# A full three-phase graph-attention, residual and layer-norm kernel: weight preparation, a dense node pass, and a software-pipelined edge pass with a carry row, under hand-placed semaphores

A Trainium2 kernel in raw Bass, reviewed for correctness before it was run.

## The reference

~~~python
import numpy as np
import jax
import jax.numpy as jnp
def _softmax(x, axis=-1):
    return jax.nn.softmax(x, axis=axis)
def _gelu(x):
    return jax.nn.gelu(x, approximate=True)
def _silu(x):
    return jax.nn.silu(x)
def _sigmoid(x):
    return jax.nn.sigmoid(x)
def _layernorm(x, axis=-1, eps=1e-05):
    m = jnp.mean(x, axis=axis, keepdims=True)
    v = jnp.var(x, axis=axis, keepdims=True)
    return (x - m) / jnp.sqrt(v + eps)
def _scatter_add(tgt, idx, src, axis=0):
    return tgt.at[idx].add(src)
def _segment_sum(src, seg, n):
    return jax.ops.segment_sum(src, seg, n)
kernel_name = 'mk_gnn_resnorm_d1_gnn_r32_aa9f8e'
def setup_inputs(seed: int=0):
    np.random.seed(seed)
    _w = jnp.asarray
    def _rec_inputs():
        import jax
        import jax.numpy as jnp
        _gk = jax.random.key(seed)
        x = -0.0001394 + 0.9999 * jax.random.normal(jax.random.fold_in(_gk, 1), (50000, 768), jnp.float32)
        src = jax.random.randint(jax.random.fold_in(_gk, 2), (25000,), 0, 50000, jnp.int32)
        dst = jnp.minimum((50000 * jax.random.uniform(jax.random.fold_in(_gk, 3), (25000,)) ** 2.0).astype(jnp.int32), 49999)
        _o = jnp.argsort(dst, stable=True)
        src = src[_o]
        dst = dst[_o]
        return (x, src, dst)
    x, src, dst = _rec_inputs()
    def _L0_gnn_setup():
        import jax, jax.numpy as jnp
        import numpy as np
        N = 50000
        E = 250000
        H = 12
        D = 64
        NEG_SLOPE = 0.2
        key = jax.random.key(seed)
        k1, k2, k3, k4, k5, k6, k7 = jax.random.split(key, 7)
        h = jax.random.normal(k1, (N, H * D), dtype=jnp.float32)
        src = jnp.concatenate([jnp.arange(N, dtype=jnp.int32), jax.random.randint(k2, (E - N,), 0, N, dtype=jnp.int32)])
        dst = jnp.concatenate([jnp.arange(N, dtype=jnp.int32), jax.random.randint(k3, (E - N,), 0, N, dtype=jnp.int32)])
        xav = 1.414 / np.sqrt(D)
        W_fc = jax.random.normal(k4, (D, D), dtype=jnp.float32) * xav
        attn_l = jax.random.normal(k5, (H, D), dtype=jnp.float32) * 0.15
        attn_r = jax.random.normal(k6, (H, D), dtype=jnp.float32) * 0.15
        W_res = jax.random.normal(k7, (D, D), dtype=jnp.float32) * xav
        return {'h': h, 'W_fc': W_fc, 'attn_l': attn_l, 'attn_r': attn_r, 'W_res': W_res, 'src': src, 'dst': dst}
    _L0_gnn_all = _L0_gnn_setup()
    _L0_gnn_in = {k: v for k, v in _L0_gnn_all.items() if k in ('W_fc', 'attn_l', 'attn_r', 'W_res')}
    del _L0_gnn_all
    return {'x': x, 'src': src, 'dst': dst, 'L0_gnn_W_fc': _L0_gnn_in['W_fc'], 'L0_gnn_attn_l': _L0_gnn_in['attn_l'], 'L0_gnn_attn_r': _L0_gnn_in['attn_r'], 'L0_gnn_W_res': _L0_gnn_in['W_res']}
def reference(x, src, dst, L0_gnn_W_fc, L0_gnn_attn_l, L0_gnn_attn_r, L0_gnn_W_res):
    import jax
    import jax.numpy as jnp
    def _L0_gnn_ref(h, W_fc, attn_l, attn_r, W_res, src, dst):
        import jax, jax.numpy as jnp
        import numpy as np
        N = 50000
        E = 250000
        H = 12
        D = 64
        NEG_SLOPE = 0.2
        n = h.shape[0]
        hh = h.reshape(n, H, D)
        ft = jnp.einsum('nhd,ed->nhe', hh, W_fc)
        a1 = jnp.einsum('nhd,hd->nh', ft, attn_l)
        a2 = jnp.einsum('nhd,hd->nh', ft, attn_r)
        e = jax.nn.leaky_relu(a1[src] + a2[dst], negative_slope=NEG_SLOPE)
        m = jax.ops.segment_max(e, dst, num_segments=n)
        ee = jnp.exp(e - m[dst])
        denom = jax.ops.segment_sum(ee, dst, num_segments=n)
        alpha = ee / denom[dst]
        agg = jax.ops.segment_sum(alpha[:, :, None] * ft[src], dst, num_segments=n)
        res = jnp.einsum('nhd,ed->nhe', hh, W_res)
        return jax.nn.relu((res + agg).reshape(n, H * D))
    x = _layernorm(x + _L0_gnn_ref(x, L0_gnn_W_fc, L0_gnn_attn_l, L0_gnn_attn_r, L0_gnn_W_res, src, dst), axis=-1)
    return x
_drawn_inputs = setup_inputs
def setup_inputs(seed=0):
    import zlib
    import numpy as np
    out = dict(_drawn_inputs(seed))
    spreads = {}
    factors = {}
    for name, (base, spread) in spreads.items():
        noise = np.random.default_rng([zlib.crc32(name.encode()), seed]).standard_normal(out[name].shape)
        drawn = base * np.exp(spread * noise) if base else spread * noise
        out[name] = jnp.asarray(drawn.astype(out[name].dtype))
    for name, factor in factors.items():
        out[name] = (out[name] * factor).astype(out[name].dtype)
    return out
~~~

## The kernel

A first version; none has passed the check yet.

The node pass projects every row, stores the per-head attention terms in a DRAM table, and writes the layer-normed answer that a node without incoming edges would have. The edge pass walks the edges, sorted by destination, in blocks of 127 plus one carry row. It takes segment maxima with two scans, sums weighted source rows with an equality-matrix matmul, applies `W_fc` after aggregation, and scatters finished rows over the first answer. All engines run skewed by a block and are tied together by counted semaphores over ring buffers.

~~~python
from contextlib import ExitStack
import concourse.bass as bass
from concourse import mybir
H, D = 12, 64
F = H * D
P = 128
C = F // P
PAIR = 2 * D + 4
EB = P - 1
EPS = 1e-5
SLOPE = 0.2
BIG = 1 << 20
APART = 1.0e33
LOWEST = -2.0e38
def gnn_program(nc, x, W_fc, attn_l, attn_r, W_res, cols, rows, out):
    fp32, i32 = mybir.dt.float32, mybir.dt.int32
    ALU, ACT = mybir.AluOpType, mybir.ActivationFunctionType
    N = x.shape[0]
    NBLK = cols.shape[1]
    G = 2 * P
    NG = -(-N // G)
    LAST0 = N - G
    FRESH = (NG - 1) * G - LAST0
    S = 4
    table = nc.dram_tensor("attention_terms", [N, 4 * C], fp32).ap()
    ctx = ExitStack()
    with ctx:
        def sb(name, shape, dt=fp32):
            return ctx.enter_context(nc.sbuf_tensor(name, shape, dt))
        def sem(name):
            return ctx.enter_context(nc.semaphore(name))
        def wait(eng, s, value):
            if not (isinstance(value, int) and value <= 0):
                eng.wait_ge(s, value)
        def hold(eng, s, value):
            if not (isinstance(value, int) and value <= 0):
                eng.wait_ge(s, value)
                eng.sem_inc(held, 1)
        psum = ctx.enter_context(nc.psum_tensor("psum", [P, 8 * 512], fp32))
        ident = sb("ident", [P, P])
        wtmp = sb("wtmp", [D, 3, D])
        attn_rows = sb("attn_rows", [H, 2, D])
        attn_cols = sb("attn_cols", [D, 2, H])
        w_node = sb("w_node", [P, C, PAIR])
        w_agg = sb("w_agg", [P, P])
        half = sb("half", [P, 1])
        zero1 = sb("zero1", [P, 1])
        held = sem("held")
        s_const, s_w, s_attn = sem("s_const"), sem("s_w"), sem("s_attn")
        s_attn_t, s_attn_c, s_wt, s_wset, s_u, s_uc = (sem(n) for n in
            ("s_attn_t", "s_attn_c", "s_wt", "s_wset", "s_u", "s_uc"))
        with nc.Block() as block:
            @block.sync
            def _(sp):
                for m, w in enumerate((W_fc, W_res, W_fc)):
                    sp.dma_start(wtmp[:, m, :], w).then_inc(s_w, 16)
                for m, a in enumerate((attn_l, attn_r)):
                    sp.dma_start(attn_rows[:, m, :], a).then_inc(s_attn, 16)
            @block.gpsimd
            def _(pool):
                nc.gpsimd.memset(ident[:], 0.0).then_inc(s_const, 1)
                nc.gpsimd.memset(half[:], -0.5).then_inc(s_const, 1)
                nc.gpsimd.memset(zero1[:], 0.0).then_inc(s_const, 1)
                nc.gpsimd.memset(w_node[:], 0.0).then_inc(s_const, 1)
                nc.gpsimd.memset(w_agg[:], 0.0).then_inc(s_const, 1)
                pool.wait_ge(s_const, 5)
                nc.gpsimd.affine_select(out=ident[:], in_=ident[:], compare_op=ALU.not_equal, fill=1.0, base=0,
                                        pattern=[[-1, P]], channel_multiplier=1).then_inc(s_const, 1)
            fc_res = psum[:, 0:D]
            res_fc = psum[:, 512:512 + D]
            aT = psum[0:D, 1024:1024 + 2 * H]
            ups = psum[:, 1536:1536 + 2 * H]
            @block.tensor
            def _(pe):
                pe.wait_ge(s_const, 6)
                pe.wait_ge(s_attn, 32)
                pe.wait_ge(s_w, 48)
                for m in range(2):
                    last = nc.tensor.transpose(aT[:, m * H:(m + 1) * H], attn_rows[:, m, :], ident[0:H, 0:H])
                last.then_inc(s_attn_t, 1)
                nc.tensor.transpose(fc_res, wtmp[:, 0:2, :].rearrange("e m d -> e (m d)"), ident[0:D, 0:D])
                nc.tensor.transpose(res_fc, wtmp[:, 1:3, :].rearrange("e m d -> e (m d)"), ident[0:D, 0:D]
                                    ).then_inc(s_wt, 1)
                pe.wait_ge(s_attn_c, 1)
                nc.tensor.matmul(ups[0:D, :], wtmp[0:D, 0, :], attn_cols[:, :, :].rearrange("p m h -> p (m h)"),
                                 start=True, stop=True)
                nc.tensor.matmul(ups[D:P, :], wtmp[0:D, 0, :], attn_cols[:, :, :].rearrange("p m h -> p (m h)"),
                                 start=True, stop=True).then_inc(s_u, 1)
            @block.vector
            def _(dve):
                dve.wait_ge(s_attn_t, 1)
                nc.vector.tensor_copy(attn_cols[:, :, :].rearrange("p m h -> p (m h)"), aT).then_inc(s_attn_c, 1)
                dve.wait_ge(s_wt, 1)
                dve.wait_ge(s_const, 6)
                nc.vector.tensor_copy(w_agg[0:D, 0:D], fc_res[0:D, :]).then_inc(s_wset, 1)
                nc.vector.tensor_copy(w_agg[D:P, D:P], res_fc[D:P, :]).then_inc(s_wset, 1)
                for c in range(C):
                    nc.vector.tensor_copy(w_node[0:D, c, 0:D], res_fc[0:D, :]).then_inc(s_wset, 1)
                    nc.vector.tensor_copy(w_node[D:P, c, D:2 * D], fc_res[D:P, :]).then_inc(s_wset, 1)
                dve.wait_ge(s_u, 1)
                for c in range(C):
                    for m in range(2):
                        for i in range(2):
                            nc.vector.tensor_copy(w_node[i * D:(i + 1) * D, c, 2 * D + 2 * (1 - m) + i:2 * D + 2 * (1 - m) + i + 1],
                                                  ups[i * D:(i + 1) * D, m * H + 2 * c + i:m * H + 2 * c + i + 1]
                                                  ).then_inc(s_uc, 1)
        with ExitStack() as phase:
            def buf(name, shape, dt=fp32):
                return phase.enter_context(nc.sbuf_tensor(name, shape, dt))
            xin = buf("xin", [P, S, 2, F])
            res = buf("res", [P, S, 2, F])
            terms = buf("terms", [P, S, 2, 4 * C])
            xT = buf("xT", [P, 2, F])
            junk = buf("junk", [P, 2, F])
            part = buf("part", [P, S, 2, 2])
            negmean = buf("negmean", [P, S, 2, 1])
            ssq = buf("ssq", [P, S, 2, 1])
            var = buf("var", [P, S, 2, 1])
            rstd = buf("rstd", [P, S, 2, 1])
            loaded = [sem(f"loaded{s}") for s in range(S)]
            stored = [sem(f"stored{s}") for s in range(S)]
            xT_ready, xT_copied, proj_ready, proj_used, terms_used = (sem(n) for n in
                ("xT_ready", "xT_copied", "proj_ready", "proj_used", "terms_used"))
            mean_ready, ssq_ready, var_ready, rstd_ready, out_ready = (sem(n) for n in
                ("mean_ready", "ssq_ready", "var_ready", "rstd_ready", "out_ready"))
            def xT_ps(t):
                return psum[:, (t % 2) * 1024:(t % 2) * 1024 + F]
            def proj_ps(t):
                at = 2048 + (t % 2) * 1024
                return psum[:, at:at + 1024].rearrange("p (b w) -> p b w", b=2)[:, :, 0:3 * PAIR].rearrange(
                    "p b (c w) -> p b c w", w=PAIR)
            def laps(eng, step, flush=None):
                full = (NG - 1) // S
                for s in range(S):
                    step(0, s)
                with eng.Fori(1, full) as lap:
                    for s in range(S):
                        step(lap, s)
                for s in range(NG - full * S):
                    step(full, s)
                if flush:
                    flush()
            def first_row(lap, s):
                return LAST0 if isinstance(lap, int) and S * lap + s == NG - 1 else lap * (S * G) + s * G
            def dram_rows(t, lap, s, n):
                return t[bass.ds(first_row(lap, s), G), :].rearrange("(p j) f -> p j f", j=2) if not isinstance(
                    lap, int) else t[first_row(lap, s):first_row(lap, s) + G, :].rearrange("(p j) f -> p j f", j=2)
            with nc.Block() as block:
                @block.sync
                def _(sp):
                    def step(lap, s):
                        wait(sp, proj_used, 2 * S * (lap - 1) + 2 * (s + 1))
                        sp.dma_start(xin[:, s], dram_rows(x, lap, s, F)).then_inc(loaded[s], 16)
                    laps(sp, step)
                @block.tensor
                def _(pe):
                    def project(lap, s, j):
                        t = 2 * s + j
                        wait(pe, xT_copied, 2 * S * lap + t + 1)
                        wait(pe, proj_used, 2 * S * lap + t - 1)
                        wait(pe, terms_used, 2 * S * lap + t - 1)
                        ps = proj_ps(t)
                        for c in range(C):
                            last = nc.tensor.matmul(ps[:, c // 3, c % 3, :], xT[:, t % 2, c * P:(c + 1) * P],
                                                    w_node[:, c, :], start=True, stop=True)
                        last.then_inc(proj_ready, 1)
                    def step(lap, s):
                        for j in range(2):
                            t = 2 * s + j
                            if j == 0:
                                pe.wait_ge(loaded[s], 16 * lap + 16)
                            wait(pe, xT_copied, 2 * S * lap + t - 1)
                            for c in range(C):
                                last = nc.tensor.transpose(xT_ps(t)[:, c * P:(c + 1) * P],
                                                           xin[:, s, j, c * P:(c + 1) * P], ident[:])
                            last.then_inc(xT_ready, 1)
                            if j:
                                project(lap, s, 0)
                            elif s:
                                project(lap, s - 1, 1)
                            elif not isinstance(lap, int) or lap:
                                project(lap - 1, S - 1, 1)
                    laps(pe, step, lambda: project((NG - 1) // S, (NG - 1) % S, 1))
                @block.scalar
                def _(act):
                    def square(lap, s, j):
                        t = 2 * s + j
                        act.wait_ge(mean_ready, 2 * S * lap + t + 1)
                        wait(act, ssq_ready, 2 * S * lap + t - 1)
                        nc.scalar.activation(junk[:, j, :], res[:, s, j, :], ACT.Square, bias=negmean[:, s, j, :],
                                             accum_out=ssq[:, s, j, :]).then_inc(ssq_ready, 1)
                    def step(lap, s):
                        for j in range(2):
                            t = 2 * s + j
                            act.wait_ge(xT_ready, 2 * S * lap + t + 1)
                            wait(act, proj_ready, 2 * S * lap + t - 1)
                            nc.scalar.copy(xT[:, t % 2, :], xT_ps(t)).then_inc(xT_copied, 1)
                            if j == 0 and (s or not isinstance(lap, int) or lap):
                                before = (lap, s - 1) if s else (lap - 1, S - 1)
                                square(*before, 0)
                                square(*before, 1)
                    def flush():
                        lap, s = (NG - 1) // S, (NG - 1) % S
                        square(lap, s, 0)
                        square(lap, s, 1)
                    laps(act, step, flush)
                @block.vector
                def _(dve):
                    def step(lap, s):
                        for j in range(2):
                            t = 2 * s + j
                            dve.wait_ge(proj_ready, 2 * S * lap + t + 1)
                            if j == 0:
                                wait(dve, stored[s], 32 * lap)
                            ps = proj_ps(t)
                            nc.vector.tensor_copy(terms[:, s, j, :].rearrange("p (b c w) -> p b c w", b=2, c=3),
                                                  ps[:, :, :, 2 * D:PAIR]).then_inc(terms_used, 1)
                            for b in range(2):
                                cut = slice(b * (F // 2), (b + 1) * (F // 2))
                                last = nc.vector.scalar_tensor_tensor(
                                    out=res[:, s, j, cut].rearrange("p (c w) -> p c w", c=3),
                                    in0=ps[:, b, :, 0:2 * D], scalar=0.0,
                                    in1=xin[:, s, j, cut].rearrange("p (c w) -> p c w", c=3),
                                    op0=ALU.max, op1=ALU.add, accum_out=part[:, s, j, b:b + 1])
                            last.then_inc(proj_used, 1)
                        if s or not isinstance(lap, int) or lap:
                            normalise(*((lap, s - 1) if s else (lap - 1, S - 1)))
                    def normalise(lap, s):
                        dve.wait_ge(rstd_ready, 2 * S * lap + 2 * s + 2)
                        for j in range(2):
                            nc.vector.tensor_scalar(res[:, s, j, :], res[:, s, j, :], negmean[:, s, j, :],
                                                    rstd[:, s, j, :], ALU.add, ALU.mult).then_inc(out_ready, 1)
                    laps(dve, step, lambda: normalise((NG - 1) // S, (NG - 1) % S))
                @block.gpsimd
                def _(pool):
                    def finish(lap, s):
                        hold(pool, ssq_ready, 2 * S * lap + 2 * s + 2)
                        nc.gpsimd.tensor_scalar(var[:, s], ssq[:, s], 1.0 / F, EPS, ALU.mult, ALU.add
                                                ).then_inc(var_ready, 1)
                        hold(pool, var_ready, S * lap + s + 1)
                        nc.gpsimd.tensor_tensor(rstd[:, s, :, 0], var[:, s, :, 0], half[:].to_broadcast([P, 2]),
                                                ALU.pow).then_inc(rstd_ready, 2)
                    def store(lap, s):
                        is_last = isinstance(lap, int) and S * lap + s == NG - 1
                        p0 = FRESH // 2 if is_last else 0
                        hold(pool, out_ready, 2 * S * lap + 2 * s + 2)
                        pool.dma_start(dram_rows(out, lap, s, F)[p0:P], res[p0:P, s]).then_inc(stored[s], 16)
                        pool.dma_start(dram_rows(table, lap, s, 4 * C)[p0:P], terms[p0:P, s]).then_inc(stored[s], 16)
                    def step(lap, s):
                        for j in range(2):
                            t = 2 * s + j
                            hold(pool, proj_used, 2 * S * lap + t + 1)
                            nc.gpsimd.tensor_scalar(negmean[:, s, j, :], part[:, s, j, 0:1], part[:, s, j, 1:2],
                                                    -1.0 / F, ALU.add, ALU.mult).then_inc(mean_ready, 1)
                        if s or not isinstance(lap, int) or lap:
                            finish(*((lap, s - 1) if s else (lap - 1, S - 1)))
                            if s > 1 or not isinstance(lap, int) or lap:
                                store(*((lap, s - 2) if s > 1 else (lap - 1, S + s - 2)))
                    def flush():
                        lap, s = (NG - 1) // S, (NG - 1) % S
                        finish(lap, s)
                        store(*((lap, s - 1) if s else (lap - 1, S - 1)))
                        store(lap, s)
                        for i in range(S):
                            pool.wait_ge(stored[i], 32 * (-(-(NG - i) // S)))
                    laps(pool, step, flush)
        with ExitStack() as phase:
            def buf(name, shape, dt=fp32):
                return phase.enter_context(nc.sbuf_tensor(name, shape, dt))
            E1 = F + H
            all_cols = buf("all_cols", [P, NBLK, 4], i32)
            same_next = buf("same_next", [P, NBLK])
            idx = buf("idx", [P, S, 4], i32)
            out_idx = buf("out_idx", [P, S], i32)
            dst_row = buf("dst_row", [P, S, P + 1], i32)
            xs = buf("xs", [P, S, E1])
            xd = buf("xd", [P, S, F])
            src_terms = buf("src_terms", [P, S, 4 * C])
            same = buf("same", [P, 2, P])
            far = buf("far", [H, 2, P + 1])
            apart = buf("apart", [H, 2, P + 2])
            xdT = buf("xdT", [P, 2, F])
            raw = buf("raw", [P, 2, H])
            score = buf("score", [P, 2, H])
            scoreT = buf("scoreT", [H, 2, P])
            ahead = buf("ahead", [H, 2, P])
            top = buf("top", [H, 2, P])
            below = buf("below", [H, 2, P])
            weightT = buf("weightT", [H, 2, P])
            weight = buf("weight", [P, 2, H])
            y = buf("y", [P, 2, E1])
            rden = buf("rden", [P, 2, H])
            zn = buf("zn", [P, 2, F])
            znT = buf("znT", [P, 2, F])
            res2 = buf("res2", [P, S, F])
            junk2 = buf("junk2", [P, 2, F])
            part2 = buf("part2", [P, S, 2])
            negmean2 = buf("negmean2", [P, S, 1])
            ssq2 = buf("ssq2", [P, S, 1])
            var2 = buf("var2", [P, S, 1])
            rstd2 = buf("rstd2", [P, S, 1])
            def proj(b):
                at = (b % 2) * 1024
                return psum[:, at:at + 1024].rearrange("p (b w) -> p b w", b=2)[:, :, 0:3 * (2 * D + 2)].rearrange(
                    "p b (c w) -> p b c w", w=2 * D + 2)
            turned = psum[:, 2048:2048 + F]
            z = psum[:, 3072:3072 + E1]
            scoreT_ps = psum[0:H, 2048 + F:2048 + F + P]
            weight_ps = psum[:, 2048 + F + P:2048 + F + P + H]
            (cols_in, sidx_a, sidx_set, cleared, ones_set) = (sem(n) for n in
                ("cols_in", "sidx_a", "sidx_set", "cleared", "ones_set"))
            rows_in, xs_in, xd_in, terms_in, out_done = ([sem(f"{n}{s}") for s in range(S)] for n in
                ("rows_in", "xs_in", "xd_in", "terms_in", "out_done"))
            (idx_set, same_set, far_set, apart_set, raw_set, score_set, max_carried, ahead_set, top_set, below_set,
             y_set, den_set, zn_set, res_set, norm_set) = (sem(n) for n in
                ("idx_set", "same_set", "far_set", "apart_set", "raw_set", "score_set", "max_carried", "ahead_set",
                 "top_set", "below_set", "y_set", "den_set", "zn_set", "res_set", "norm_set"))
            (xd_turned, resid_done, scoreT_done, weight_done, z_done, zn_turned, proj_done) = (sem(n) for n in
                ("xd_turned", "resid_done", "scoreT_done", "weight_done", "z_done", "zn_turned", "proj_done"))
            (weight_copied, xdT_copied, scoreT_copied, exp_done, sum_carried, znT_copied, ssq_set) = (sem(n) for n in
                ("weight_copied", "xdT_copied", "scoreT_copied", "exp_done", "sum_carried", "znT_copied", "ssq_set"))
            (out_idx_set, mean_set, var_set, rstd_set) = (sem(n) for n in ("out_idx_set", "mean_set", "var_set", "rstd_set"))
            class Blk:
                def __init__(self, lap, s):
                    self.lap, self.s = (lap, s) if 0 <= s < S else (lap + s // S, s % S)
                    self.n = self.s + S * self.lap
                    self.there = not isinstance(lap, int) or 0 <= self.n < NBLK
                    self.i = self.s % 2
                def uses(self, k=1):
                    return 16 * k * (self.lap + 1)
            def walk(eng, step, ahead_by=0, behind_by=0):
                def at(lap, s):
                    def blk(k=0):
                        b = Blk(lap, s + k)
                        return b if b.there else None
                    return blk
                full = (NBLK - 3) // S
                for s in range(-ahead_by, S):
                    step(at(0, s))
                with eng.Fori(1, full) as lap:
                    for s in range(S):
                        step(at(lap, s))
                for n in range(S * full, NBLK + behind_by):
                    step(at(full, n - S * full))
            with nc.Block() as block:
                @block.sync
                def _(sp):
                    sp.dma_start(all_cols[:], cols).then_inc(cols_in, 16)
                    def step(blk):
                        if b := blk():
                            hold(sp, apart_set, b.n - S + 1)
                            hold(sp, same_set, 2 * (b.n - S + 1))
                            row = rows[bass.ds(b.n, 1), :] if not isinstance(b.n, int) else rows[b.n:b.n + 1, :]
                            sp.dma_start(dst_row[:, b.s, :], row.to_broadcast([P, P + 1])).then_inc(rows_in[b.s], 16)
                    walk(sp, step)
                @block.gpsimd
                def _(pool):
                    nc.gpsimd.memset(xs[:, :, 0:F], 0.0).then_inc(cleared, 1)
                    nc.gpsimd.memset(xs[:, :, F:E1], 1.0).then_inc(cleared, 1)
                    nc.gpsimd.memset(xd[:], 0.0).then_inc(cleared, 1)
                    nc.gpsimd.memset(src_terms[:], 0.0).then_inc(cleared, 1)
                    nc.gpsimd.memset(apart[:], 0.0).then_inc(cleared, 1)
                    pool.wait_ge(cleared, 5)
                    nc.gpsimd.memset(xs[0:1, 0, F:E1], 0.0).then_inc(ones_set, 1)
                    pool.wait_ge(sidx_set, 1)
                    pool.wait_ge(ones_set, 1)
                    def load(b):
                        for used in (xd_in, terms_in, xs_in):
                            hold(pool, used[b.s], b.uses() - 16)
                        hold(pool, same_set, 2 * (b.n - S + 1))
                        col = all_cols[:, bass.ds(b.n, 1), :] if not isinstance(b.n, int) else all_cols[:, b.n:b.n + 1, :]
                        nc.gpsimd.tensor_copy(idx[:, b.s:b.s + 1, :], col).then_inc(idx_set, 1)
                        hold(pool, idx_set, b.n + 1)
                        for dest, table_, k, freed, count, done in (
                                (xd[:, b.s, :], x, 1, res_set, b.n - S + 1, xd_in),
                                (src_terms[:, b.s, :], table, 0, raw_set, b.n - S + 1, terms_in),
                                (xs[:, b.s, 0:F], x, 0, y_set, 2 * (b.n - S + 1), xs_in)):
                            if not (isinstance(count, int) and count <= 0):
                                hold(pool, freed, count)
                            nc.gpsimd.indirect_dma_start(
                                out=dest, out_offset=None, in_=table_,
                                in_offset=bass.IndirectOffsetOnAxis(ap=idx[:, b.s, k:k + 1], axis=0),
                                bounds_check=N - 1, oob_is_err=False).then_inc(done[b.s], 16)
                    def step(blk):
                        if b := blk(2):
                            load(b)
                        if b := blk(-1):
                            hold(pool, res_set, b.n + 1)
                            nc.gpsimd.tensor_scalar(negmean2[:, b.s, :], part2[:, b.s, 0:1], part2[:, b.s, 1:2],
                                                    -1.0 / F, ALU.add, ALU.mult).then_inc(mean_set, 1)
                            hold(pool, ssq_set, b.n + 1)
                            nc.gpsimd.tensor_scalar(var2[:, b.s, :], ssq2[:, b.s, :], 1.0 / F, EPS, ALU.mult, ALU.add
                                                    ).then_inc(var_set, 1)
                            hold(pool, var_set, b.n + 1)
                            nc.gpsimd.tensor_tensor(rstd2[:, b.s, :], var2[:, b.s, :], half[:], ALU.pow
                                                    ).then_inc(rstd_set, 1)
                        if b := blk(-2):
                            hold(pool, out_done[b.s], b.uses() - 16)
                            col = (all_cols[:, bass.ds(b.n, 1), 3] if not isinstance(b.n, int) else
                                   all_cols[:, b.n:b.n + 1, 3])
                            nc.gpsimd.tensor_copy(out_idx[:, b.s:b.s + 1], col).then_inc(out_idx_set, 1)
                            hold(pool, out_idx_set, b.n + 1)
                            hold(pool, norm_set, b.n + 1)
                            nc.gpsimd.indirect_dma_start(
                                out=out, out_offset=bass.IndirectOffsetOnAxis(ap=out_idx[:, b.s:b.s + 1], axis=0),
                                in_=res2[:, b.s, :], in_offset=None,
                                bounds_check=N - 1, oob_is_err=False).then_inc(out_done[b.s], 16)
                    walk(pool, step, 2, 2)
                    for s in range(S):
                        pool.wait_ge(out_done[s], 16 * (-(-(NBLK - s) // S)))
                @block.tensor
                def _(pe):
                    def step(blk):
                        if b := blk(1):
                            pe.wait_ge(xd_in[b.s], b.uses())
                            wait(pe, znT_copied, b.n - 1)
                            wait(pe, weight_copied, b.n)
                            for c in range(C):
                                last = nc.tensor.transpose(turned[:, c * P:(c + 1) * P],
                                                           xd[:, b.s, c * P:(c + 1) * P], ident[:])
                            last.then_inc(xd_turned, 1)
                        if b := blk():
                            pe.wait_ge(y_set, 2 * (b.n + 1))
                            pe.wait_ge(same_set, 2 * (b.n + 1))
                            wait(pe, zn_set, b.n)
                            wait(pe, sum_carried, b.n)
                            nc.tensor.matmul(z[:, 0:512], same[:, b.i, :], y[:, b.i, 0:512], start=True, stop=True)
                            nc.tensor.matmul(z[:, 512:E1], same[:, b.i, :], y[:, b.i, 512:E1], start=True, stop=True
                                             ).then_inc(z_done, 1)
                        if b := blk(1):
                            pe.wait_ge(xdT_copied, b.n + 1)
                            wait(pe, res_set, b.n - 1)
                            ps = proj(b.i)
                            for c in range(C):
                                last = nc.tensor.matmul(ps[:, c // 3, c % 3, :], xdT[:, b.i, c * P:(c + 1) * P],
                                                        w_node[:, c, 0:2 * D + 2], start=(c % 3 == 0), stop=(c % 3 == 2))
                            last.then_inc(resid_done, 1)
                        if b := blk():
                            pe.wait_ge(zn_set, b.n + 1)
                            if blk(1):
                                pe.wait_ge(xdT_copied, b.n + 2)
                            for c in range(C):
                                last = nc.tensor.transpose(turned[:, c * P:(c + 1) * P],
                                                           zn[:, b.i, c * P:(c + 1) * P], ident[:])
                            last.then_inc(zn_turned, 1)
                        if b := blk(1):
                            pe.wait_ge(score_set, b.n + 1)
                            if blk():
                                pe.wait_ge(znT_copied, b.n)
                            nc.tensor.transpose(scoreT_ps, score[:, b.i, :], ident[:]).then_inc(scoreT_done, 1)
                        if b := blk():
                            pe.wait_ge(znT_copied, b.n + 1)
                            ps = proj(b.i)
                            for c in range(C):
                                last = nc.tensor.matmul(ps[:, c // 3, c % 3, 0:2 * D], znT[:, b.i, c * P:(c + 1) * P],
                                                        w_agg[:], start=False, stop=(c % 3 == 2),
                                                        skip_group_check=True)
                            last.then_inc(proj_done, 1)
                        if b := blk(1):
                            hold(pe, exp_done, b.n + 1)
                            nc.tensor.transpose(weight_ps, weightT[:, b.i, :], ident[0:H, 0:H]).then_inc(weight_done, 1)
                    walk(pe, step, 1)
                @block.scalar
                def _(act):
                    def step(blk):
                        if b := blk(1):
                            act.wait_ge(xd_turned, b.n + 1)
                            wait(act, resid_done, b.n - 1)
                            nc.scalar.copy(xdT[:, b.i, :], turned).then_inc(xdT_copied, 1)
                        if b := blk():
                            act.wait_ge(z_done, b.n + 1)
                            if nxt := blk(1):
                                act.wait_ge(xs_in[nxt.s], nxt.uses())
                                nc.scalar.copy(xs[0:1, nxt.s, :], z[0:1, :]).then_inc(sum_carried, 1)
                            act.wait_ge(zn_turned, b.n + 1)
                            wait(act, proj_done, b.n - 1)
                            nc.scalar.copy(znT[:, b.i, :], turned).then_inc(znT_copied, 1)
                        if b := blk(1):
                            act.wait_ge(scoreT_done, b.n + 1)
                            wait(act, below_set, b.n - 1)
                            nc.scalar.copy(scoreT[:, b.i, 1:P], scoreT_ps[:, 1:P]).then_inc(scoreT_copied, 1)
                            act.wait_ge(below_set, b.n + 1)
                            wait(act, weight_done, b.n - 1)
                            nc.scalar.activation(weightT[:, b.i, :], below[:, b.i, :], ACT.Exp).then_inc(exp_done, 1)
                            act.wait_ge(weight_done, b.n + 1)
                            wait(act, y_set, 2 * (b.n - 1))
                            nc.scalar.copy(weight[:, b.i, :], weight_ps).then_inc(weight_copied, 1)
                        if b := blk(-1):
                            act.wait_ge(mean_set, b.n + 1)
                            wait(act, ssq_set, b.n - 1)
                            nc.scalar.activation(junk2[:, b.i, :], res2[:, b.s, :], ACT.Square,
                                                 bias=negmean2[:, b.s, :], accum_out=ssq2[:, b.s, :]
                                                 ).then_inc(ssq_set, 1)
                    walk(act, step, 1, 1)
                @block.vector
                def _(dve):
                    dve.wait_ge(cols_in, 16)
                    nc.vector.tensor_tensor(same_next[:], all_cols[:, :, 2], all_cols[:, :, 3], ALU.is_equal
                                            ).then_inc(sidx_a, 1)
                    dve.wait_ge(sidx_a, 1)
                    nc.vector.scalar_tensor_tensor(out=all_cols[:, :, 3], in0=same_next[:], scalar=float(BIG),
                                                   in1=all_cols[:, :, 1], op0=ALU.mult, op1=ALU.add
                                                   ).then_inc(sidx_set, 1)
                    dve.wait_ge(cleared, 5)
                    dve.wait_ge(ones_set, 1)
                    nc.vector.memset(top[:, 1, P - 1:P], 0.0).then_inc(ones_set, 1)
                    dve.wait_ge(ones_set, 2)
                    def step(blk):
                        if b := blk():
                            dve.wait_ge(weight_copied, b.n + 1)
                            dve.wait_ge(xs_in[b.s], b.uses())
                            wait(dve, sum_carried, b.n)
                            wait(dve, z_done, b.n - 1)
                            nc.vector.tensor_tensor(
                                y[:, b.i, 0:F].rearrange("p (h d) -> p h d", d=D),
                                xs[:, b.s, 0:F].rearrange("p (h d) -> p h d", d=D),
                                weight[:, b.i, :].unsqueeze(2).to_broadcast([P, H, D]), ALU.mult).then_inc(y_set, 1)
                            nc.vector.tensor_tensor(y[:, b.i, F:E1], xs[:, b.s, F:E1], weight[:, b.i, :], ALU.mult
                                                    ).then_inc(y_set, 1)
                        if b := blk(-1):
                            dve.wait_ge(proj_done, b.n + 1)
                            wait(dve, out_done[b.s], b.uses() - 16)
                            ps = proj(b.i)
                            for k in range(2):
                                cut = slice(k * (F // 2), (k + 1) * (F // 2))
                                last = nc.vector.scalar_tensor_tensor(
                                    out=res2[:, b.s, cut].rearrange("p (c w) -> p c w", c=3),
                                    in0=ps[:, k, :, 0:2 * D], scalar=0.0,
                                    in1=xd[:, b.s, cut].rearrange("p (c w) -> p c w", c=3),
                                    op0=ALU.max, op1=ALU.add, accum_out=part2[:, b.s, k:k + 1])
                            last.then_inc(res_set, 1)
                        if b := blk(1):
                            dve.wait_ge(rows_in[b.s], b.uses())
                            dve.wait_ge(idx_set, b.n + 1)
                            wait(dve, z_done, b.n - 1)
                            nc.vector.tensor_scalar(same[:, b.i, 1:P], dst_row[:, b.s, 1:P], idx[:, b.s, 2:3], None,
                                                    ALU.is_equal).then_inc(same_set, 1)
                            nc.vector.tensor_scalar(same[:, b.i, 0:1], dst_row[:, b.s, P - 1:P], idx[:, b.s, 2:3],
                                                    None, ALU.is_equal).then_inc(same_set, 1)
                            wait(dve, apart_set, b.n - 1)
                            nc.vector.tensor_scalar(far[:, b.i, :], dst_row[0:H, b.s, :], APART, None, ALU.mult
                                                    ).then_inc(far_set, 1)
                            dve.wait_ge(far_set, b.n + 1)
                            wait(dve, top_set, b.n - 1)
                            nc.vector.tensor_tensor(apart[:, b.i, 1:P + 1], far[:, b.i, 0:P], far[:, b.i, 1:P + 1],
                                                    ALU.subtract).then_inc(apart_set, 1)
                        if b := blk():
                            dve.wait_ge(z_done, b.n + 1)
                            if blk(1):
                                dve.wait_ge(sum_carried, b.n + 1)
                            wait(dve, zn_set, b.n - 1)
                            nc.vector.reciprocal(rden[:, b.i, :], z[:, F:E1]).then_inc(den_set, 1)
                            dve.wait_ge(den_set, b.n + 1)
                            wait(dve, zn_turned, b.n - 1)
                            nc.vector.tensor_tensor(
                                zn[:, b.i, :].rearrange("p (h d) -> p h d", d=D),
                                z[:, 0:F].rearrange("p (h d) -> p h d", d=D),
                                rden[:, b.i, :].unsqueeze(2).to_broadcast([P, H, D]), ALU.mult).then_inc(zn_set, 1)
                        if b := blk(1):
                            dve.wait_ge(resid_done, b.n + 1)
                            dve.wait_ge(terms_in[b.s], b.uses())
                            wait(dve, score_set, b.n - 1)
                            nc.vector.tensor_tensor(
                                raw[:, b.i, :].rearrange("p (a c m) -> p a c m", a=2, m=2),
                                proj(b.i)[:, :, :, 2 * D:2 * D + 2],
                                src_terms[:, b.s, :].rearrange("p (a c w) -> p a c w", a=2, w=4)[:, :, :, 2:4],
                                ALU.add).then_inc(raw_set, 1)
                            dve.wait_ge(raw_set, b.n + 1)
                            wait(dve, scoreT_done, b.n - 1)
                            nc.vector.scalar_tensor_tensor(out=score[:, b.i, :], in0=raw[:, b.i, :], scalar=SLOPE,
                                                           in1=raw[:, b.i, :], op0=ALU.mult, op1=ALU.max
                                                           ).then_inc(score_set, 1)
                            wait(dve, below_set, b.n - 1)
                            wait(dve, top_set, b.n)
                            nc.vector.tensor_copy(scoreT[:, b.i, 0:1], top[:, 1 - b.i, P - 1:P]
                                                  ).then_inc(max_carried, 1)
                            dve.wait_ge(max_carried, b.n + 1)
                            dve.wait_ge(scoreT_copied, b.n + 1)
                            dve.wait_ge(apart_set, b.n + 1)
                            nc.vector.tensor_tensor_scan(ahead[:, b.i, :], apart[:, b.i, 0:P], scoreT[:, b.i, :],
                                                         LOWEST, ALU.add, ALU.max).then_inc(ahead_set, 1)
                            dve.wait_ge(ahead_set, b.n + 1)
                            wait(dve, exp_done, b.n - 1)
                            nc.vector.tensor_tensor_scan(top[:, b.i, ::-1], apart[:, b.i, P:0:-1],
                                                         ahead[:, b.i, ::-1], LOWEST, ALU.add, ALU.max
                                                         ).then_inc(top_set, 1)
                            dve.wait_ge(top_set, b.n + 1)
                            nc.vector.tensor_tensor(below[:, b.i, :], scoreT[:, b.i, :], top[:, b.i, :], ALU.subtract
                                                    ).then_inc(below_set, 1)
                        if b := blk(-1):
                            dve.wait_ge(rstd_set, b.n + 1)
                            nc.vector.tensor_scalar(res2[:, b.s, :], res2[:, b.s, :], negmean2[:, b.s, :],
                                                    rstd2[:, b.s, :], ALU.add, ALU.mult).then_inc(norm_set, 1)
                    walk(dve, step, 1, 1)
_INS = ['x', 'L0_gnn_W_fc', 'L0_gnn_attn_l', 'L0_gnn_attn_r', 'L0_gnn_W_res']
def kernel(**inputs):
    import numpy as _np
    import concourse.bacc as _bacc
    from concourse import mybir as _mybir
    from concourse.bass_utils import run_bass_kernel_spmd as _run
    x = _np.ascontiguousarray(inputs['x'])
    src, dst = _np.asarray(inputs['src']), _np.asarray(inputs['dst'])
    n, e = x.shape[0], src.shape[0]
    blocks = -(-e // EB)
    pad = blocks * EB - e
    none = _np.full((1,), n, src.dtype)
    srcs = _np.concatenate([none, src, _np.full((pad + 1,), n, src.dtype)])
    dsts = _np.concatenate([_np.full((1,), -1, dst.dtype), dst, _np.full((pad + 1,), n, dst.dtype)])
    at = EB * _np.arange(blocks)[None, :] + _np.arange(P)[:, None]
    cols = _np.stack([srcs[at], dsts[at], dsts[at], dsts[at + 1]], axis=-1)
    cols[0, :, 0:2] = n
    cols[0, :, 3] = cols[0, :, 2]
    rows = dsts[EB * _np.arange(blocks)[:, None] + _np.arange(P + 1)[None, :]]
    nc = _bacc.Bacc("TRN2", target_bir_lowering=False, num_devices=1)
    named = {k: _np.ascontiguousarray(inputs[k]) for k in _INS}
    named['edge_cols'], named['dst_rows'] = _np.ascontiguousarray(cols), _np.ascontiguousarray(rows)
    arrays, args = {}, []
    for name, a in named.items():
        arrays[f"in_{name}_dram"] = a
        args.append(nc.dram_tensor(f"in_{name}_dram", a.shape, _mybir.dt.from_np(a.dtype), kind="ExternalInput").ap())
    args.append(nc.dram_tensor("out_0_dram", x.shape, _mybir.dt.float32, kind="ExternalOutput").ap())
    gnn_program(nc, *args)
    r = _run(nc, [arrays], core_ids=[0])
    return r.results[0]["out_0_dram"]
~~~

## The check

The check is the build for the chip, then a run in the instruction-level simulator with its race detector on. The run must end, and the outputs must be finite and agree with the reference within bounds. The ways it can end:

A. it passes
B. a data race: two accesses to the same memory (SBUF, PSUM or DRAM) that nothing orders, a PSUM bank conflict among them
C. a semaphore race: a wait that different increments can meet, or an increment or clear that is not ordered with a wait and can change what the wait sees
D. deadlock or hang: instructions wait on each other for ever, whether the build finds the cycle, the simulator stops, or the run times out
E. NaN or inf turns up in an output or on the way
F. wrong values: finite, but they differ from the reference by more than the check allows
G. a read of memory that was never written or still holds another tile's data, or an access out of bounds
H. the build refuses the kernel: no space, an operand or instruction that the hardware rules do not allow, or a check of the builder such as low-precision accumulation
I. the chip stops the program with an error

## The review, before the run

**PSUM, edge pass.** Banks 0-3 hold `proj(b)` by parity, banks 4-5 hold `turned`, and bank 5 also holds `scoreT_ps` and `weight_ps`. Banks 6-7 hold `z`.

Bank 5 is the tightest. The order within step m is:
- PE transposes xd after `wait(pe, weight_copied, b.n)` and `znT_copied`, and ACT copies it out.
- PE transposes zn after `xdT_copied, b.n + 2`, and ACT copies it out.
- PE transposes the score after `pe.wait_ge(znT_copied, b.n)`.
- PE transposes the weight after `exp_done`. That follows `below_set`, which follows `scoreT_copied`.

Every pair is ordered. In the last step (m=196) there is no next block. The `y_set` wait there already implies that the weight was copied out.

For `z`, DVE waits for `sum_carried` before it reads, so the ACT read of row 0 never meets it. PE waits for both `zn_set` and `sum_carried` before overwriting.

**Accumulation bits.** The residual uses `start=(c % 3 == 0)`, once per bank. The Trainium skill's PSUM page says such a start clears the whole bank's bits. Columns c%3=1,2 therefore overwrite and set their bits, and the later `start=False` aggregate adds. No other start touches that bank in between, because `res_set` guards its reuse.

**Counts, node pass.** NG=196 and full=48, so the laps are 0, 1..47 and 48, with four groups each.
- LAST0=49744 and FRESH=176 give p0=88. The last store covers rows 49920..49999 only.
- The final wait is 32*49=1568 per slot, which matches.
- `stored[s]` at 32*lap guards `res` and `terms`. `proj_used` guards `xin`.
- The T-1 waits match the two-deep rings `xT`, `xT_ps` and `proj_ps`.

**Counts, edge pass.** NBLK=197 and full=48. Dynamic steps run from 4 to 191, and the farthest look-ahead is block 193.
- The final `out_done` waits are 50, 49, 49 and 49 increments of 16, which is correct.
- Gathers are gated by `res_set`, `raw_set` and `y_set` of block n-4, and `idx` by `same_set`.
- The two-deep rings (`same`, `far`, `apart`, `score`, `top`, `below`, `weight`, `zn`, `znT`) each wait on the reader of block n-2.

**Progress.** ACT's square waits on the pool mean, which needs `res_set` from DVE item 2 of the same step. DVE's `norm` comes last and waits on pool's `rstd`, which needs that square. `load(m+2)` needs only block m-2. No cycle was found, including steps -2, -1, 197 and 198.

**Same-engine dependences.** The VectorE page warns that back-to-back dependent operations can read stale data. `far_set`, `den_set`, `raw_set`, `ahead_set` and `top_set` are all waited on.

**Semaphores.** `ones_set` is raised by pool and then by DVE, but DVE waits for the first increment before making its own. `held` is raised by several engines and never waited on. The DMAs on `stored`, `s_w` and `s_attn` are waited for at the full sum.

**Uninitialised reads.** Carry and padding rows use index n, which the bounds check skips. `xs`, `xd`, `src_terms` and `apart` are cleared first, and `top[:, 1, P-1:P]` is set for block 0. Later padding rows see stale but finite rows and are never scattered, since their index is at least n.

**Numerics.** `far` reaches 5e37 and `LOWEST` plus the largest gap is about -2.5e38, so both stay finite. Equal destinations give exactly 0. BIG+n is below 2^24, so the fp32 index arithmetic is exact. Every denominator is at least about 1, because the segment's maximum has weight 1 or carries a denominator of at least 1.

**Layout.** `w_node` columns are [a2,a2,a1,a1] per pair. The edge pass takes a2 from columns 2D..2D+1 and a1 from `2:4`, which agrees. `fc_res` and `res_fc` supply the right halves of both block-diagonal matrices. Both accumulated sums use add.

**Least trusted.** Successive scatters into `out` are in flight together, with only `out_done[b.s]` per slot. They are safe because each segment ends in exactly one row, so no row repeats. That holds if overlap is judged by the rows actually written. Builder acceptance of the reversed scan operands and of pool `ALU.pow` comes next.

Chances: A 64%, B 11%, C 5%, D 5%, E 2%, F 3%, G 2%, H 7%, I 1%.

Forecast: A

## The result

The version passed the check.

## Why

The kernel holds because each ring, bank and carry row has a wait tied to its last reader, and the sums keep their scale. Only one run is shown and nothing was left out of it, so every slip named below is not run.

**Bank 5, shared by `turned`, `scoreT_ps` and `weight_ps`.** Within a step PE uses it four times, and each reuse follows ACT's copy of the previous contents. The lines are `wait(pe, weight_copied, b.n)`, `pe.wait_ge(xdT_copied, b.n + 2)`, `pe.wait_ge(znT_copied, b.n)` and `hold(pe, exp_done, b.n + 1)`. Dropping the `weight_copied` wait would let the next xd transposes write bank 5 while ACT copies `weight_ps`.

**`z`, read by two engines.** ACT takes row 0 as the carry and DVE reads the whole tile. `dve.wait_ge(sum_carried, b.n + 1)` keeps the two reads apart, and PE waits for both `zn_set` and `sum_carried` before writing again. Without the DVE wait, both engines could read one bank and quadrant at once. The Trainium skill's PSUM page counts even two reads as a collision.

**Residual and aggregate in one accumulator.** The residual uses `start=(c % 3 == 0)`, one clear per bank, and the aggregate uses `start=False`. Block b+1's residual goes to the other parity, and `wait(pe, res_set, b.n - 1)` protects a parity before its reuse. With `start=True` for every c, later clears would drop the bits of earlier columns. On a chip the aggregate would then overwrite their residual and give finite wrong values.

**Softmax across blocks.** Row 127 of block b has the same edge index as row 0 of block b+1, because the stride is `EB = P - 1`. Column 0 of `same` is built from `dst_row[:, b.s, P - 1:P]`, so row 0 of `z` is the unnormalised sum of the last segment. Its maximum travels through `top[:, 1 - b.i, P - 1:P]`. The sum is therefore rescaled by exp(old maximum − new maximum). The row's own gather uses index n and is skipped, so the carry is the only data there. ACT writes it after `act.wait_ge(xs_in[nxt.s], nxt.uses())`, and `y` reads it after `sum_carried`.

**Range.** No scan value can fall below about −2.0e38 − 5.0e37 = −2.5e38, which is inside fp32. Equal destinations subtract to exactly 0. An `APART` ten times larger would make `far` 5e38 at the highest node, which is infinite.

**Output rows.** The last dense group starts at 49744 and stores from p0 = 88, so the node pass writes rows 49920 to 49999 once. Storing it whole would write rows 49744 to 49919 twice. In the edge pass, only the last edge of a segment keeps an in-bounds `out_idx`. Carry and padding rows get `BIG` + n, since their third and fourth columns are equal, and the other edges have `BIG` added. No two scatters write the same row of `out`.

**Progress.** `load(m+2)` needs only work of block m−2, and ACT's square and DVE's final scaling come last in their steps. The final waits match the counts: 32·49 = 1568 per store slot, and 50, 49, 49 and 49 scatters per output slot.

**Not settled.** The pass does not show how the race detector judges concurrent scatters into `out`. It does not show which ordering the ends of the blocks supply when a phase reuses memory. It does not isolate any single wait as necessary.

## On a chip

A chip run would still have to confirm that the separate scatters into `out` stay independent; the code gives them distinct rows, and the DMA page asks for unique indices within one DMA. It would also test the accuracy of the ScalarE `Exp`, which the ScalarE page says is not fp32-exact, and of GpSimd `ALU.pow`, on which nothing shown speaks.

## The review in hindsight

The forecast was right. The deciding step was walking each ring with its block number: a two-deep ring waits for the reader of block n−2, a four-deep ring for block n−4, and the last step skips the waits on a next block. Together with the four-step order on bank 5, that answered the race and deadlock suspicions about the rings and that bank by lines of code rather than by general trust.

The accumulation-bit paragraph was also decisive. It checked that exactly one start falls in each bank, and that no other start reaches that bank before the aggregate adds.

One small weakness is real. "Both accumulated sums use add" was stated as checked, but no line says how `accum_out` combines values when `op0` is max and `op1` is add. The pass is consistent with summing, since the mean and the normalised rows come from it. Before the run it was an assumption and belonged beside the builder-acceptance doubts.

The scatters into `out` were named least trusted, and the condition on how overlap is judged was stated rather than hidden.

## What to carry to other kernels

In a hand-synchronised pipeline, write down for every ring the block whose reader frees the slot, turn it into a count, and check it in the first trip, the loop and the tail.
When one PSUM bank serves several uses, list them in issue order and find the wait before each; treat two readers on different engines as a conflict, as the PSUM page does.
When a matmul is to add onto an earlier group, count the starts in that bank, because on trn2 each start clears the bits of the whole bank in the quadrants it writes.
